# A change to a kernel

A Trainium2 kernel in Tile for eight cores. Each change is traced through the code before it is run; then its result is given, and at the end why.

## The reference

~~~python
import numpy as np
import jax
import jax.numpy as jnp
def _softmax(x, axis=-1):
    return jax.nn.softmax(x, axis=axis)
def _gelu(x):
    return jax.nn.gelu(x, approximate=True)
def _silu(x):
    return jax.nn.silu(x)
def _sigmoid(x):
    return jax.nn.sigmoid(x)
def _layernorm(x, axis=-1, eps=1e-05):
    m = jnp.mean(x, axis=axis, keepdims=True)
    v = jnp.var(x, axis=axis, keepdims=True)
    return (x - m) / jnp.sqrt(v + eps)
def _scatter_add(tgt, idx, src, axis=0):
    return tgt.at[idx].add(src)
def _segment_sum(src, seg, n):
    return jax.ops.segment_sum(src, seg, n)
kernel_name = 'mk_adj_preln_d1_adj_r2_4c57ce'
def setup_float32(seed: int=0):
    np.random.seed(seed)
    _w = jnp.asarray
    def _rec_inputs():
        import jax
        import jax.numpy as jnp
        _gk = jax.random.key(0)
        x = -0.0005207 + 1.001 * jax.random.normal(jax.random.fold_in(_gk, 1), (4096, 128), jnp.float32)
        _a = jax.random.bernoulli(jax.random.fold_in(_gk, 2), 0.00390625, (4096, 4096))
        _a = jnp.logical_or(_a, jnp.eye(4096, dtype=bool))
        _af = _a.astype(jnp.float32)
        _af = _af * jax.random.uniform(jax.random.fold_in(_gk, 3), (4096, 4096), jnp.float32, 0.05, 1)
        adj = _af
        return (x, adj)
    x, adj = _rec_inputs()
    def _L0_gnn_setup():
        import jax, jax.numpy as jnp
        import numpy as np
        N = 4096
        D = 128
        L = 3
        def _cxin_conv(x, a, eps, W, b):
            ax = a @ x
            h = ax + (1.0 + eps[0]) * ax
            for i in range(L):
                h = jax.nn.relu(h @ W[i].T + b[i])
            return h
        key = jax.random.key(0)
        ks = jax.random.split(key, 8)
        s = 1.0 / np.sqrt(D)
        return {'x1': jax.random.normal(ks[0], (N, D), jnp.float32), 'x2': jax.random.normal(ks[1], (N, D), jnp.float32), 'G1': jax.random.uniform(ks[2], (N, N), jnp.float32), 'G2': jax.random.uniform(ks[3], (N, N), jnp.float32), 'eps1': jnp.zeros((1,), jnp.float32), 'eps2': jnp.zeros((1,), jnp.float32), 'W1': jax.random.normal(ks[4], (L, D, D), jnp.float32) * s, 'b1': jnp.zeros((L, D), jnp.float32), 'W2': jax.random.normal(ks[5], (L, D, D), jnp.float32) * s, 'b2': jnp.zeros((L, D), jnp.float32), 'Wm': jax.random.normal(ks[6], (D, 2 * D), jnp.float32) * (1.0 / np.sqrt(2 * D)), 'bm': jnp.zeros((D,), jnp.float32)}
    _L0_gnn_all = _L0_gnn_setup()
    _L0_gnn_in = {k: v for k, v in _L0_gnn_all.items() if k in ('x2', 'eps1', 'eps2', 'W1', 'b1', 'W2', 'b2', 'Wm', 'bm')}
    del _L0_gnn_all
    return {'x': x, 'adj': adj, 'L0_gnn_x2': _L0_gnn_in['x2'], 'L0_gnn_eps1': _L0_gnn_in['eps1'], 'L0_gnn_eps2': _L0_gnn_in['eps2'], 'L0_gnn_W1': _L0_gnn_in['W1'], 'L0_gnn_b1': _L0_gnn_in['b1'], 'L0_gnn_W2': _L0_gnn_in['W2'], 'L0_gnn_b2': _L0_gnn_in['b2'], 'L0_gnn_Wm': _L0_gnn_in['Wm'], 'L0_gnn_bm': _L0_gnn_in['bm']}
def reference_float32(x, adj, L0_gnn_x2, L0_gnn_eps1, L0_gnn_eps2, L0_gnn_W1, L0_gnn_b1, L0_gnn_W2, L0_gnn_b2, L0_gnn_Wm, L0_gnn_bm):
    import jax
    import jax.numpy as jnp
    def _L0_gnn_ref(x1, x2, G1, G2, eps1, eps2, W1, b1, W2, b2, Wm, bm):
        import jax, jax.numpy as jnp
        import numpy as np
        N = 4096
        D = 128
        L = 3
        def _cxin_conv(x, a, eps, W, b):
            ax = a @ x
            h = ax + (1.0 + eps[0]) * ax
            for i in range(L):
                h = jax.nn.relu(h @ W[i].T + b[i])
            return h
        out1 = _cxin_conv(x1, G1, eps1, W1, b1)
        out2 = _cxin_conv(x2, G2, eps2, W2, b2)
        merged = jnp.concatenate((out1, out2), axis=1)
        return merged @ Wm.T + bm
    h = jnp.maximum(_layernorm(x, axis=-1), 0.0)
    x = x + _L0_gnn_ref(h, L0_gnn_x2, adj, adj, L0_gnn_eps1, L0_gnn_eps2, L0_gnn_W1, L0_gnn_b1, L0_gnn_W2, L0_gnn_b2, L0_gnn_Wm, L0_gnn_bm)
    return x
_drawn_inputs = setup_float32
def setup_float32(seed=0):
    import zlib
    import numpy as np
    out = dict(_drawn_inputs(seed))
    spreads = {'L0_gnn_b1': (0.0, 0.301), 'L0_gnn_b2': (0.0, 0.302), 'L0_gnn_bm': (0.0, 0.1)}
    factors = {}
    for name, (base, spread) in spreads.items():
        noise = np.random.default_rng([zlib.crc32(name.encode()), seed]).standard_normal(out[name].shape)
        drawn = base * np.exp(spread * noise) if base else spread * noise
        out[name] = jnp.asarray(drawn.astype(out[name].dtype))
    for name, factor in factors.items():
        out[name] = (out[name] * factor).astype(out[name].dtype)
    return out
def setup_inputs():
    return {k: jnp.asarray(v).astype(jnp.bfloat16) for k, v in setup_float32(0).items()}
def reference(**inputs):
    out = reference_float32(**{k: v.astype(jnp.float32) for k, v in inputs.items()})
    return jax.tree.map(lambda v: v.astype(jnp.bfloat16), out)
~~~

## The kernel

This version passes the check below.

~~~python
from concourse import mybir
import concourse.bass as bass
from concourse.kernels.custom_comms.operand import get_peer_info
from concourse.libnrt import PhysicalAddress, logical_to_physical_core_id
from concourse.masks import make_identity
BF16 = mybir.dt.bfloat16
F32 = mybir.dt.float32
ACTF = mybir.ActivationFunctionType
ALU = mybir.AluOpType
N, D, P = 4096, 128, 128
R = N // 8
IT = R // 32
NCH = 4
CJ = N // NCH
QJ = CJ // 4
ROWS = CJ // P
NB = ROWS // 2
H = R // 2
def core_at(arm, logical):
    return PhysicalAddress.from_phys(logical_to_physical_core_id(logical, arm.node_id_4), node_id=arm.node_id_4)
def input_shard_spec():
    ax = ("core_a", "core_b", "hbm")
    return {"adj": (ax, None)}
def kernel(tc, ins, outs):
    nc = tc.nc
    x, adj, x2 = ins["x"], ins["adj"], ins["L0_gnn_x2"]
    W = [ins["L0_gnn_W1"], ins["L0_gnn_W2"]]
    Bv = [ins["L0_gnn_b1"], ins["L0_gnn_b2"]]
    EPS = [ins["L0_gnn_eps1"], ins["L0_gnn_eps2"]]
    Wm, bm = ins["L0_gnn_Wm"], ins["L0_gnn_bm"]
    out = outs[0]
    pid = nc.sync.partition_id()
    import contextlib
    with contextlib.ExitStack() as st:
        pool = st.enter_context(tc.sbuf_pool(name="sbuf", bufs=1))
        psacc = st.enter_context(tc.psum_pool(name="psacc", bufs=1))
        psw = st.enter_context(tc.psum_pool(name="psw", bufs=4))
        every = pool.tile([P, 8, 4 * D], BF16, name="every")
        ident = pool.tile([P, P], BF16, name="ident")
        make_identity(nc, ident[:])
        adj_sb, x_sb, x2_sb = [], [], []
        for k in range(NCH):
            at = pool.tile([P, IT, QJ], BF16, name=f"adj{k}")
            xt = pool.tile([P, ROWS, D], BF16, name=f"x{k}")
            x2t = pool.tile([P, ROWS, D], BF16, name=f"x2{k}")
            nc.sync.dma_start(out=xt[:], in_=x[k * CJ:(k + 1) * CJ, :].rearrange("(p s) f -> p s f", p=P))
            nc.sync.dma_start(out=x2t[:], in_=x2[k * CJ:(k + 1) * CJ, :].rearrange("(p s) f -> p s f", p=P))
            for a in range(4):
                c0 = k * CJ + a * QJ
                nc.sync.dma_start(out=at[32 * a:32 * a + 32, :, :],
                                  in_=adj[:, c0:c0 + QJ].rearrange("(t r) j -> r t j", r=32))
            adj_sb.append(at); x_sb.append(xt); x2_sb.append(x2t)
        w_sb = pool.tile([P, 8, D], BF16, name="w_sb")
        for b in range(2):
            nc.gpsimd.dma_start(out=w_sb[:, 3 * b:3 * b + 3, :], in_=W[b][:, :, :].rearrange("l o d -> o l d"))
        nc.gpsimd.dma_start(out=w_sb[:, 6:8, :], in_=Wm[:, :].rearrange("o (t d) -> o t d", t=2))
        bcol = pool.tile([P, 2, 3], BF16, name="bcol")
        with nc.allow_non_contiguous_dma(reason="small bias columns"):
            for b in range(2):
                nc.gpsimd.dma_start(out=bcol[:, b, :], in_=Bv[b][:, :].rearrange("l d -> d l"))
        bf = pool.tile([P, 2, 3], F32, name="bf")
        nc.gpsimd.tensor_copy(bf[:], bcol[:])
        epsb = pool.tile([P, 2], BF16, name="epsb")
        for b in range(2):
            nc.gpsimd.dma_start(out=epsb[:, b:b + 1], in_=EPS[b][:].unsqueeze(0).to_broadcast([P, 1]))
        sc = pool.tile([P, 2], F32, name="sc")
        nc.gpsimd.tensor_scalar(sc[:], epsb[:], 2.0, None, op0=ALU.add)
        bmb = pool.tile([P, D], BF16, name="bmb")
        nc.gpsimd.dma_start(out=bmb[:], in_=bm[:].unsqueeze(0).to_broadcast([P, D]))
        xr = pool.tile([P, 4, D], BF16, name="xr")
        nc.sync.dma_start(out=xr[:].rearrange("p (h q) f -> p h (q f)", h=2), in_=x[bass.ds(pid * R, R), :].rearrange("(h p q) f -> p h (q f)", h=2, q=2))
        res = pool.tile([P, 4, D], F32, name="res")
        nc.gpsimd.tensor_tensor(out=res[:], in0=xr[:], in1=bmb[:].unsqueeze(1).to_broadcast([P, 4, D]), op=ALU.add)
        wT = pool.tile([P, 8, D], BF16, name="wT")
        for m in range(8):
            pt = psw.tile([P, D], BF16, name="pt", tag="w")
            nc.tensor.transpose(pt[:], w_sb[:, m, :], ident[:])
            nc.scalar.copy(out=wT[:, m, :], in_=pt[:])
        acc = [[psacc.tile([P, H], F32, name=f"acc{b}{h}") for h in range(2)] for b in range(2)]
        nc.gpsimd.memset(every[:], 0.0)
        epst = pool.tile([P, 1], F32, name="epst")
        nc.gpsimd.memset(epst[:], 1e-5)
        for k in range(NCH):
            aT = pool.tile([P, NB, R, 2], BF16, name=f"aT{k}")
            a32 = adj_sb[k][:].bitcast(F32)
            o32 = aT[:].rearrange("p b n t -> p (b n t)").bitcast(F32).rearrange("p (b n) -> p b n", b=NB)
            for b in range(NB):
                src = a32.rearrange("p t (c b) -> p t c b", b=NB)[:, :, :, b]
                nc.vector.transpose(o32[:, b, :].rearrange("p (t r) -> p t r", t=IT), src)
            stt = pool.tile([P, ROWS // 2, 6], F32, name=f"st{k}")
            for s in range(ROWS // 2):
                nc.vector.bn_stats(out=stt[:, s, :], in_=x_sb[k][:, 2 * s:2 * s + 2, :].rearrange("p s f -> p f s"))
            v = stt[:].rearrange("p s (t c) -> p (s t) c", t=2)
            rstd = pool.tile([P, ROWS], F32, name=f"rstd{k}")
            nc.scalar.activation(rstd[:], v[:, :, 2], ACTF.Sqrt, bias=epst[:], scale=1.0 / D)
            nc.vector.reciprocal(rstd[:], rstd[:])
            nb = pool.tile([P, ROWS], F32, name=f"nb{k}")
            nc.vector.scalar_tensor_tensor(out=nb[:], in0=v[:, :, 1], scalar=-1.0, in1=rstd[:], op0=ALU.mult, op1=ALU.mult)
            h = pool.tile([P, ROWS, D], BF16, name=f"h{k}")
            for s in range(ROWS):
                nc.scalar.activation(h[:, s, :], x_sb[k][:, s, :], ACTF.Relu, bias=nb[:, s:s + 1], scale=rstd[:, s:s + 1])
            for br, src in ((1, x2_sb[k]), (0, h)):
                for s in range(ROWS):
                    for hf in range(2):
                        nc.tensor.matmul(acc[br][hf][:], src[:, s, :],
                                         aT[:, s // 2, hf * H:(hf + 1) * H, s % 2],
                                         start=(k == 0 and s == 0), stop=(k == NCH - 1 and s == ROWS - 1))
        mine = pool.tile([P, 4, D], BF16, name="mine")
        for hf in range(2):
            cur = []
            for br in range(2):
                t = pool.tile([P, H], BF16, name=f"ax{br}{hf}")
                if br == 0:
                    nc.scalar.activation(t[:], acc[br][hf][:], ACTF.Copy, scale=sc[:, br:br + 1])
                else:
                    nc.vector.tensor_scalar(t[:], acc[br][hf][:], sc[:, br:br + 1], None, op0=ALU.mult)
                cur.append(t)
            for l in range(3):
                nxt = []
                for br in range(2):
                    pm = psw.tile([P, H], F32, name="pm", tag="w")
                    nc.tensor.matmul(pm[:], wT[:, 3 * br + l, :], cur[br][:], start=True, stop=True)
                    t = pool.tile([P, H], BF16, name=f"h{br}{hf}{l}")
                    if br == 0:
                        nc.scalar.activation(t[:], pm[:], ACTF.Relu, bias=bf[:, br, l:l + 1])
                    else:
                        nc.vector.tensor_scalar(t[:], pm[:], bf[:, br, l:l + 1], 0.0, op0=ALU.add, op1=ALU.max)
                    nxt.append(t)
                cur = nxt
            for q in range(2):
                po = psw.tile([P, D], F32, name="po", tag="w")
                for br in range(2):
                    nc.tensor.matmul(po[:], cur[br][:].rearrange("f (p q) -> f p q", q=2)[:, :, q], wT[:, 6 + br, :], start=(br == 0), stop=(br == 1))
                nc.vector.tensor_tensor(out=mine[:, 2 * hf + q, :], in0=po[:], in1=res[:, 2 * hf + q, :], op=ALU.add)
        for t in range(2):
            pass
        nc.sync.dma_start(out=out[0:R, :].rearrange("(h p q) f -> p h q f", h=2, q=2), in_=mine[:].rearrange("p (h q) f -> p h q f", h=2))
        with tc.collective(replica_groups=[list(range(8))], shared_outs=[every[:]], sems=1) as cc:
            (recv,) = cc.sems
            for arm in tc.SwitchCoreId([mybir.EngineType.Pool]):
                rank = arm.logical % 8
                root = arm.logical - rank
                peers = [core_at(arm, root + r) for r in range(8)]
                if rank:
                    to = get_peer_info(arm.pa, peers[0])
                    cc.remote_dma(every[:, rank, :], mine[:].rearrange("p t f -> p (t f)"), remote_sem=recv,
                                  pid=to.peer_pid, routing_id=to.peer_routing_id, dma_engine_mask=to.peer_dma_mask)
                else:
                    cc.wait_entry_barrier(synchronizes=[every[:]])
                    inc = sum(get_peer_info(peers[r], peers[0]).peer_dma_mask.bit_count() for r in range(1, 8))
                    cc.wait_inc(recv, inc, acquire=[every[:]])
        nc.sync.dma_start(out=out[R:, :].rearrange("(c h p q) f -> p (c h) (q f)", c=7, h=2, q=2),
                          in_=every[:, 1:, :].rearrange("p c (h z) -> p (c h) z", h=2))
~~~

## The check

Each version is built for the chip and then run in the instruction-level simulator with its race detector on. The run must end, and the outputs must be finite and agree with the reference within bounds. A version can fail by a data race, a semaphore race, a deadlock, NaN or inf, wrong values, a read of memory that it has not written, or a refusal by the build. The simulator fills memory that was never written with NaN and refuses most reads of bytes that still belong to an earlier tile. Tile gives a tile its slot at its first write; tiles of one tag take their slots in the order in which the code first writes them, while other ready work may be reordered; a deadlock over slots is found when the kernel is built.

## Change 1, to the kernel above

~~~diff
--- before.py
+++ after.py
@@ -1,3 +1,4 @@
+import contextlib
 from concourse import mybir
 import concourse.bass as bass
 from concourse.kernels.custom_comms.operand import get_peer_info
@@ -7,20 +8,22 @@
 F32 = mybir.dt.float32
 ACTF = mybir.ActivationFunctionType
 ALU = mybir.AluOpType
+ENG = mybir.EngineType
 N, D, P = 4096, 128, 128
 R = N // 8
-IT = R // 32
 NCH = 4
 CJ = N // NCH
 QJ = CJ // 4
-ROWS = CJ // P
-NB = ROWS // 2
-H = R // 2
+S = CJ // P
+NB = S // 2
+PIECES = [(0, 256), (256, 128), (384, 128)]
+PARTS = [(0, 384), (384, 128)]
+WARM = 9
+def input_shard_spec():
+    return {"adj": (("core_a", "core_b", "hbm"), None)}
 def core_at(arm, logical):
-    return PhysicalAddress.from_phys(logical_to_physical_core_id(logical, arm.node_id_4), node_id=arm.node_id_4)
-def input_shard_spec():
-    ax = ("core_a", "core_b", "hbm")
-    return {"adj": (ax, None)}
+    return PhysicalAddress.from_phys(
+        logical_to_physical_core_id(logical, arm.node_id_4), node_id=arm.node_id_4)
 def kernel(tc, ins, outs):
     nc = tc.nc
     x, adj, x2 = ins["x"], ins["adj"], ins["L0_gnn_x2"]
@@ -29,125 +32,241 @@
     EPS = [ins["L0_gnn_eps1"], ins["L0_gnn_eps2"]]
     Wm, bm = ins["L0_gnn_Wm"], ins["L0_gnn_bm"]
     out = outs[0]
-    pid = nc.sync.partition_id()
-    import contextlib
     with contextlib.ExitStack() as st:
         pool = st.enter_context(tc.sbuf_pool(name="sbuf", bufs=1))
         psacc = st.enter_context(tc.psum_pool(name="psacc", bufs=1))
         psw = st.enter_context(tc.psum_pool(name="psw", bufs=4))
-        every = pool.tile([P, 8, 4 * D], BF16, name="every")
+        every = pool.tile([P, 8, 4, D], BF16, name="every")
+        mine = pool.tile([P, 4, D], BF16, name="mine")
+        zero = pool.tile([P, 512], BF16, name="zero")
         ident = pool.tile([P, P], BF16, name="ident")
+        epst = pool.tile([P, 1], F32, name="epst")
+        nc.gpsimd.memset(epst[:], 1e-5)
+        nc.gpsimd.memset(zero[:], 0.0)
         make_identity(nc, ident[:])
-        adj_sb, x_sb, x2_sb = [], [], []
-        for k in range(NCH):
-            at = pool.tile([P, IT, QJ], BF16, name=f"adj{k}")
-            xt = pool.tile([P, ROWS, D], BF16, name=f"x{k}")
-            x2t = pool.tile([P, ROWS, D], BF16, name=f"x2{k}")
-            nc.sync.dma_start(out=xt[:], in_=x[k * CJ:(k + 1) * CJ, :].rearrange("(p s) f -> p s f", p=P))
-            nc.sync.dma_start(out=x2t[:], in_=x2[k * CJ:(k + 1) * CJ, :].rearrange("(p s) f -> p s f", p=P))
+        nc.gpsimd.memset(every[:], 0.0)
+        coll = st.enter_context(tc.collective(
+            replica_groups=[list(range(8))], shared_outs=[every[:]], sems=len(PARTS)))
+        xt = [pool.tile([P, S, D], BF16, name=f"x{k}") for k in range(NCH)]
+        x2t = [pool.tile([P, S, D], BF16, name=f"xx{k}") for k in range(NCH)]
+        ht = [pool.tile([P, S, D], BF16, name=f"h{k}") for k in range(NCH)]
+        at = [[pool.tile([P, n // 32, QJ], BF16, name=f"adj{k}_{i}") for i, (_, n) in enumerate(PIECES)]
+              for k in range(NCH)]
+        aT = [[pool.tile([P, NB, n, 2], BF16, name=f"aT{k}_{i}") for i, (_, n) in enumerate(PIECES)]
+              for k in range(NCH)]
+        w_sb = pool.tile([P, 8, D], BF16, name="w_sb")
+        wT = pool.tile([P, 8, D], BF16, name="wT")
+        bcol = pool.tile([P, 2, 3], BF16, name="bcol")
+        bf = pool.tile([P, 2, 3], F32, name="bf")
+        epsb = pool.tile([P, 2], BF16, name="epsb")
+        sc = pool.tile([P, 2], F32, name="sc")
+        bmb = pool.tile([P, D], BF16, name="bmb")
+        xr = pool.tile([P, 4, D], BF16, name="xr")
+        res = pool.tile([P, 4, D], F32, name="res")
+        scr = pool.tile([P, 1], F32, name="scr")
+        acc = [[psacc.tile([P, n], F32, name=f"acc{b}{i}") for i, (_, n) in enumerate(PARTS)] for b in range(2)]
+        def load_x(dst, src, k):
+            nc.sync.dma_start(out=dst[k][:], in_=src[k * CJ:(k + 1) * CJ, :].rearrange("(p s) f -> p s f", p=P))
+        def load_adj(k, i):
+            r0, n = PIECES[i]
             for a in range(4):
                 c0 = k * CJ + a * QJ
-                nc.sync.dma_start(out=at[32 * a:32 * a + 32, :, :],
-                                  in_=adj[:, c0:c0 + QJ].rearrange("(t r) j -> r t j", r=32))
-            adj_sb.append(at); x_sb.append(xt); x2_sb.append(x2t)
-        w_sb = pool.tile([P, 8, D], BF16, name="w_sb")
-        for b in range(2):
-            nc.gpsimd.dma_start(out=w_sb[:, 3 * b:3 * b + 3, :], in_=W[b][:, :, :].rearrange("l o d -> o l d"))
-        nc.gpsimd.dma_start(out=w_sb[:, 6:8, :], in_=Wm[:, :].rearrange("o (t d) -> o t d", t=2))
-        bcol = pool.tile([P, 2, 3], BF16, name="bcol")
+                nc.sync.dma_start(out=at[k][i][32 * a:32 * a + 32, :, :],
+                                  in_=adj[r0:r0 + n, c0:c0 + QJ].rearrange("(t r) j -> r t j", r=32))
+        def load_small():
+            for b in range(2):
+                nc.sync.dma_start(out=w_sb[:, 3 * b:3 * b + 3, :], in_=W[b][:, :, :].rearrange("l o d -> o l d"))
+            nc.sync.dma_start(out=w_sb[:, 6:8, :], in_=Wm[:, :].rearrange("o (t d) -> o t d", t=2))
+            pid = nc.sync.partition_id()
+            for r0, n in PARTS:
+                q = n // P
+                nc.sync.dma_start(out=xr[:, r0 // P:r0 // P + q, :],
+                                  in_=x[bass.ds(pid * R + r0, n), :].rearrange("(p q) f -> p q f", q=q))
         with nc.allow_non_contiguous_dma(reason="small bias columns"):
             for b in range(2):
                 nc.gpsimd.dma_start(out=bcol[:, b, :], in_=Bv[b][:, :].rearrange("l d -> d l"))
-        bf = pool.tile([P, 2, 3], F32, name="bf")
-        nc.gpsimd.tensor_copy(bf[:], bcol[:])
-        epsb = pool.tile([P, 2], BF16, name="epsb")
         for b in range(2):
             nc.gpsimd.dma_start(out=epsb[:, b:b + 1], in_=EPS[b][:].unsqueeze(0).to_broadcast([P, 1]))
-        sc = pool.tile([P, 2], F32, name="sc")
+        nc.gpsimd.dma_start(out=bmb[:], in_=bm[:].unsqueeze(0).to_broadcast([P, D]))
+        nc.gpsimd.tensor_copy(bf[:], bcol[:])
         nc.gpsimd.tensor_scalar(sc[:], epsb[:], 2.0, None, op0=ALU.add)
-        bmb = pool.tile([P, D], BF16, name="bmb")
-        nc.gpsimd.dma_start(out=bmb[:], in_=bm[:].unsqueeze(0).to_broadcast([P, D]))
-        xr = pool.tile([P, 4, D], BF16, name="xr")
-        nc.sync.dma_start(out=xr[:].rearrange("p (h q) f -> p h (q f)", h=2), in_=x[bass.ds(pid * R, R), :].rearrange("(h p q) f -> p h (q f)", h=2, q=2))
-        res = pool.tile([P, 4, D], F32, name="res")
-        nc.gpsimd.tensor_tensor(out=res[:], in0=xr[:], in1=bmb[:].unsqueeze(1).to_broadcast([P, 4, D]), op=ALU.add)
-        wT = pool.tile([P, 8, D], BF16, name="wT")
-        for m in range(8):
-            pt = psw.tile([P, D], BF16, name="pt", tag="w")
-            nc.tensor.transpose(pt[:], w_sb[:, m, :], ident[:])
-            nc.scalar.copy(out=wT[:, m, :], in_=pt[:])
-        acc = [[psacc.tile([P, H], F32, name=f"acc{b}{h}") for h in range(2)] for b in range(2)]
-        nc.gpsimd.memset(every[:], 0.0)
-        epst = pool.tile([P, 1], F32, name="epst")
-        nc.gpsimd.memset(epst[:], 1e-5)
-        for k in range(NCH):
-            aT = pool.tile([P, NB, R, 2], BF16, name=f"aT{k}")
-            a32 = adj_sb[k][:].bitcast(F32)
-            o32 = aT[:].rearrange("p b n t -> p (b n t)").bitcast(F32).rearrange("p (b n) -> p b n", b=NB)
+        def transposes(k, i):
+            r0, n = PIECES[i]
+            a32 = at[k][i][:].bitcast(F32).rearrange("p t (c b) -> p t c b", b=NB)
+            o32 = aT[k][i][:].rearrange("p b n t -> p (b n t)").bitcast(F32).rearrange("p (b t r) -> p b t r", b=NB, r=32)
             for b in range(NB):
-                src = a32.rearrange("p t (c b) -> p t c b", b=NB)[:, :, :, b]
-                nc.vector.transpose(o32[:, b, :].rearrange("p (t r) -> p t r", t=IT), src)
-            stt = pool.tile([P, ROWS // 2, 6], F32, name=f"st{k}")
-            for s in range(ROWS // 2):
-                nc.vector.bn_stats(out=stt[:, s, :], in_=x_sb[k][:, 2 * s:2 * s + 2, :].rearrange("p s f -> p f s"))
-            v = stt[:].rearrange("p s (t c) -> p (s t) c", t=2)
-            rstd = pool.tile([P, ROWS], F32, name=f"rstd{k}")
-            nc.scalar.activation(rstd[:], v[:, :, 2], ACTF.Sqrt, bias=epst[:], scale=1.0 / D)
-            nc.vector.reciprocal(rstd[:], rstd[:])
-            nb = pool.tile([P, ROWS], F32, name=f"nb{k}")
-            nc.vector.scalar_tensor_tensor(out=nb[:], in0=v[:, :, 1], scalar=-1.0, in1=rstd[:], op0=ALU.mult, op1=ALU.mult)
-            h = pool.tile([P, ROWS, D], BF16, name=f"h{k}")
-            for s in range(ROWS):
-                nc.scalar.activation(h[:, s, :], x_sb[k][:, s, :], ACTF.Relu, bias=nb[:, s:s + 1], scale=rstd[:, s:s + 1])
-            for br, src in ((1, x2_sb[k]), (0, h)):
-                for s in range(ROWS):
-                    for hf in range(2):
-                        nc.tensor.matmul(acc[br][hf][:], src[:, s, :],
-                                         aT[:, s // 2, hf * H:(hf + 1) * H, s % 2],
-                                         start=(k == 0 and s == 0), stop=(k == NCH - 1 and s == ROWS - 1))
-        mine = pool.tile([P, 4, D], BF16, name="mine")
-        for hf in range(2):
-            cur = []
-            for br in range(2):
-                t = pool.tile([P, H], BF16, name=f"ax{br}{hf}")
-                if br == 0:
-                    nc.scalar.activation(t[:], acc[br][hf][:], ACTF.Copy, scale=sc[:, br:br + 1])
-                else:
-                    nc.vector.tensor_scalar(t[:], acc[br][hf][:], sc[:, br:br + 1], None, op0=ALU.mult)
-                cur.append(t)
-            for l in range(3):
-                nxt = []
+                nc.vector.transpose(o32[:, b], a32[:, :, :, b])
+        rstd = [pool.tile([P, S], F32, name=f"rstd{k}") for k in range(NCH)]
+        nb = [pool.tile([P, S], F32, name=f"nb{k}") for k in range(NCH)]
+        stt = [pool.tile([P, S // 2, 6], F32, name=f"st{k}") for k in range(NCH)]
+        def ln_stats(k):
+            for s in range(S // 2):
+                nc.vector.bn_stats(out=stt[k][:, s, :], in_=xt[k][:, 2 * s:2 * s + 2, :].rearrange("p s f -> p f s"))
+            v = stt[k][:].rearrange("p s (t c) -> p (s t) c", t=2)
+            nc.scalar.activation(rstd[k][:], v[:, :, 2], ACTF.Sqrt, bias=epst[:], scale=1.0 / D)
+        def ln_finish(k):
+            v = stt[k][:].rearrange("p s (t c) -> p (s t) c", t=2)
+            nc.vector.reciprocal(rstd[k][:], rstd[k][:])
+            nc.vector.scalar_tensor_tensor(out=nb[k][:], in0=v[:, :, 1], scalar=-1.0, in1=rstd[k][:], op0=ALU.mult, op1=ALU.mult)
+            for s in range(S):
+                nc.scalar.activation(ht[k][:, s, :], xt[k][:, s, :], ACTF.Relu, bias=nb[k][:, s:s + 1], scale=rstd[k][:, s:s + 1])
+        started = set()
+        def gemm(k, i, br, last=False):
+            r0, n = PIECES[i]
+            part = 0 if r0 < PARTS[0][1] else 1
+            o = r0 - PARTS[part][0]
+            src = (ht if br == 0 else x2t)[k]
+            for s in range(S):
+                key = (br, part, o)
+                nc.tensor.matmul(acc[br][part][:, o:o + n], src[:, s, :], aT[k][i][:, s // 2, :, s % 2],
+                                 start=key not in started, stop=(k == NCH - 1 and s == S - 1),
+                                 skip_group_check=True)
+                started.add(key)
+        def w_transposes():
+            for m in range(8):
+                pt = psw.tile([P, D], BF16, name="pt", tag="w")
+                nc.tensor.transpose(pt[:], w_sb[:, m, :], ident[:])
+                nc.scalar.copy(out=wT[:, m, :], in_=pt[:])
+            nc.gpsimd.tensor_tensor(out=res[:], in0=xr[:], in1=bmb[:].unsqueeze(1).to_broadcast([P, 4, D]), op=ALU.add)
+        def mlp_steps(part):
+            r0, n = PARTS[part]
+            q = n // P
+            cur = [None, None]
+            def evac():
                 for br in range(2):
-                    pm = psw.tile([P, H], F32, name="pm", tag="w")
+                    t = pool.tile([P, n], BF16, name=f"ax{br}{part}")
+                    if br == 0:
+                        nc.scalar.activation(t[:], acc[br][part][:], ACTF.Copy, scale=sc[:, br:br + 1])
+                    else:
+                        nc.vector.tensor_scalar(t[:], acc[br][part][:], sc[:, br:br + 1], None, op0=ALU.mult)
+                    cur[br] = t
+            def layer(l):
+                for br in range(2):
+                    pm = psw.tile([P, n], F32, name="pm", tag="w")
                     nc.tensor.matmul(pm[:], wT[:, 3 * br + l, :], cur[br][:], start=True, stop=True)
-                    t = pool.tile([P, H], BF16, name=f"h{br}{hf}{l}")
+                    t = pool.tile([P, n], BF16, name=f"h{br}{part}{l}")
                     if br == 0:
                         nc.scalar.activation(t[:], pm[:], ACTF.Relu, bias=bf[:, br, l:l + 1])
                     else:
                         nc.vector.tensor_scalar(t[:], pm[:], bf[:, br, l:l + 1], 0.0, op0=ALU.add, op1=ALU.max)
-                    nxt.append(t)
-                cur = nxt
-            for q in range(2):
-                po = psw.tile([P, D], F32, name="po", tag="w")
-                for br in range(2):
-                    nc.tensor.matmul(po[:], cur[br][:].rearrange("f (p q) -> f p q", q=2)[:, :, q], wT[:, 6 + br, :], start=(br == 0), stop=(br == 1))
-                nc.vector.tensor_tensor(out=mine[:, 2 * hf + q, :], in0=po[:], in1=res[:, 2 * hf + q, :], op=ALU.add)
-        for t in range(2):
-            pass
-        nc.sync.dma_start(out=out[0:R, :].rearrange("(h p q) f -> p h q f", h=2, q=2), in_=mine[:].rearrange("p (h q) f -> p h q f", h=2))
-        with tc.collective(replica_groups=[list(range(8))], shared_outs=[every[:]], sems=1) as cc:
-            (recv,) = cc.sems
-            for arm in tc.SwitchCoreId([mybir.EngineType.Pool]):
+                    cur[br] = t
+            def merge():
+                po = psw.tile([P, q, D], F32, name="po", tag="w")
+                for j in range(q):
+                    for br in range(2):
+                        nc.tensor.matmul(po[:, j, :], cur[br][:].rearrange("f (p q) -> f p q", q=q)[:, :, j],
+                                         wT[:, 6 + br, :], start=(br == 0), stop=(br == 1))
+                nc.vector.tensor_tensor(out=mine[:, r0 // P:r0 // P + q, :], in0=po[:],
+                                        in1=res[:, r0 // P:r0 // P + q, :], op=ALU.add)
+            return [evac] + [lambda l=l: layer(l) for l in range(3)] + [merge]
+        def gather(part):
+            r0, n = PARTS[part]
+            q0, q = r0 // P, n // P
+            recv = coll.sems[part]
+            for arm in tc.SwitchCoreId([ENG.Pool]):
                 rank = arm.logical % 8
                 root = arm.logical - rank
                 peers = [core_at(arm, root + r) for r in range(8)]
                 if rank:
                     to = get_peer_info(arm.pa, peers[0])
-                    cc.remote_dma(every[:, rank, :], mine[:].rearrange("p t f -> p (t f)"), remote_sem=recv,
-                                  pid=to.peer_pid, routing_id=to.peer_routing_id, dma_engine_mask=to.peer_dma_mask)
+                    coll.remote_dma(every[:, rank, q0:q0 + q, :], mine[:, q0:q0 + q, :], remote_sem=recv,
+                                    pid=to.peer_pid, routing_id=to.peer_routing_id, dma_engine_mask=to.peer_dma_mask)
                 else:
-                    cc.wait_entry_barrier(synchronizes=[every[:]])
+                    coll.wait_entry_barrier(synchronizes=[every[:]])
                     inc = sum(get_peer_info(peers[r], peers[0]).peer_dma_mask.bit_count() for r in range(1, 8))
-                    cc.wait_inc(recv, inc, acquire=[every[:]])
-        nc.sync.dma_start(out=out[R:, :].rearrange("(c h p q) f -> p (c h) (q f)", c=7, h=2, q=2),
-                          in_=every[:, 1:, :].rearrange("p c (h z) -> p (c h) z", h=2))
+                    coll.wait_inc(recv, inc, acquire=[every[:, 1:, q0:q0 + q, :]])
+        def store(part):
+            r0, n = PARTS[part]
+            q0, q = r0 // P, n // P
+            o = out[:, :].rearrange("(c r) f -> c r f", c=8)[:, r0:r0 + n, :].rearrange("c (p q) f -> p c (q f)", q=q)
+            nc.sync.dma_start(out=o[:, 1:, :], in_=every[:, 1:, q0:q0 + q, :].rearrange("p c q f -> p c (q f)"))
+        def store_own(part):
+            r0, n = PARTS[part]
+            q0, q = r0 // P, n // P
+            nc.sync.dma_start(out=out[r0:r0 + n, :].rearrange("(p q) f -> p (q f)", q=q),
+                              in_=mine[:, q0:q0 + q, :].rearrange("p q f -> p (q f)"))
+        with tc.manual_schedule(engines={ENG.PE, ENG.Activation, ENG.DVE, ENG.SP}):
+            load_x(xt, x, 0)
+            load_x(x2t, x2, 0)
+            load_adj(0, 0)
+            load_x(xt, x, 1)
+            load_adj(0, 1)
+            load_adj(0, 2)
+            load_x(x2t, x2, 1)
+            load_adj(1, 0)
+            load_x(xt, x, 2)
+            load_adj(1, 1)
+            load_adj(1, 2)
+            load_x(x2t, x2, 2)
+            load_adj(2, 0)
+            load_x(xt, x, 3)
+            load_adj(2, 1)
+            load_adj(2, 2)
+            load_x(x2t, x2, 3)
+            load_small()
+            load_adj(3, 0)
+            load_adj(3, 1)
+            load_adj(3, 2)
+            nc.scalar.activation(scr[:], epst[:], ACTF.Sqrt)
+            wp = psw.tile([P, 512], F32, name="wp", tag="w")
+            for _ in range(WARM):
+                nc.tensor.matmul(wp[:], zero[:, 0:P], zero[:], start=True, stop=True)
+            ln_stats(0)
+            transposes(0, 0)
+            ln_finish(0)
+            gemm(0, 0, 1)
+            gemm(0, 0, 0)
+            ln_stats(1)
+            transposes(0, 1)
+            transposes(0, 2)
+            ln_finish(1)
+            for br in (1, 0):
+                gemm(0, 1, br)
+                gemm(0, 2, br)
+            transposes(1, 0)
+            ln_stats(2)
+            gemm(1, 0, 1)
+            gemm(1, 0, 0)
+            transposes(1, 1)
+            transposes(1, 2)
+            ln_finish(2)
+            for br in (1, 0):
+                gemm(1, 1, br)
+                gemm(1, 2, br)
+            transposes(2, 0)
+            ln_stats(3)
+            gemm(2, 0, 1)
+            gemm(2, 0, 0)
+            transposes(2, 1)
+            transposes(2, 2)
+            ln_finish(3)
+            for br in (1, 0):
+                gemm(2, 1, br)
+                gemm(2, 2, br)
+            w_transposes()
+            transposes(3, 0)
+            gemm(3, 0, 1)
+            gemm(3, 0, 0)
+            transposes(3, 1)
+            gemm(3, 1, 1)
+            gemm(3, 1, 0)
+            m0, m1 = mlp_steps(0), mlp_steps(1)
+            m0[0]()
+            transposes(3, 2)
+            gemm(3, 2, 1)
+            gemm(3, 2, 0)
+            m0[1]()
+            m1[0]()
+            m0[2]()
+            m1[1]()
+            m0[3]()
+            m1[2]()
+            m0[4]()
+            m1[3]()
+            m1[4]()
+            store_own(0)
+            store_own(1)
+        gather(0)
+        gather(1)
+        store(0)
+        store(1)
~~~

### Trace

1. Hunks in the diff's order.
 - Constants: `PIECES` splits the 512 rows into 256, 128 and 128. `PARTS` splits them into 384 and 128. `S` replaces `ROWS`.
 - Tiles: `every` becomes 4-D, `zero` and `scr` are new, and `at` and `aT` are split by piece. `acc[b][i]` becomes [128,384] and [128,128] F32.
 - The collective is opened early with two semaphores.
 - Loads: weights and `xr` move to the SP queue, and `xr` takes a new row order.
 - Layer norm is split into `ln_stats` and `ln_finish`.
 - `gemm` gains a `started` set and `skip_group_check=True`.
 - The MLP, gather and store run per part, inside and after a `manual_schedule`.

2. Does PSUM fit? `psacc` holds four names at one bank each: 384 × 4 = 1536 bytes and 128 × 4 = 512 bytes, each padded to one bank. `psw` has tag `w` with 4 slots. The largest `w` tile is `wp`, 512 × 4 = 2048 bytes. The total is 4 + 4 = 8 banks, which is exactly the PSUM.

3. Is SBUF at risk? Per partition, `at` takes 4 × 8192 bytes and `aT` takes 4 × 8192. `xt`, `x2t` and `ht` take 8192 each, and so does `every`. That is near 100 KiB, far below the limit.

4. Do the transposes keep their shapes? For piece 0, `at` is [128, 8, 256] bf16, or [128, 8, 128] as F32, split as c=32, b=4. `a32[:, :, :, b]` is [128, 8, 32]. `o32` has 4 × 256 words viewed as (b=4, t=8, r=32), so `o32[:, b]` is [128, 8, 32]. For pieces 1 and 2, t is 4. The word pairs columns 2b and 2b+1 of each 8-column group, and `aT[k][i][:, s // 2, :, s % 2]` picks column s. It matches `(p s)` in `load_x`: partition 32a+c holds row 256a+8c+s of the chunk.

5. Are the layer-norm values written before use? `ln_finish(1)` precedes `gemm(1, 0, 0)`, `ln_finish(2)` precedes `gemm(2, 0, 0)`, and `ln_finish(3)` precedes `gemm(3, 0, 0)`. On ACT, the Sqrt of `ln_stats(k)` always stands before the Relus of `ln_finish(k)`, and it needs only `bn_stats` standing earlier on DVE. No crossed wait appears.

6. How do the flags act in the shared accumulator? `key = (br, part, o)`, and `start=key not in started`. `PIECES[0]` gives part 0, o=0, columns 0–255. `PIECES[1]` has r0=256, below 384, so it gives part 0, o=256, columns 256–383. Both lie in `acc[br][0]`, the same 2 KiB bank. `PIECES[2]` gives part 1, o=0, a bank of its own. The question is whether two starts in one bank can harm each other.

7. First trips for br=1. `gemm(0, 0, 1)`, s=0: the key (1,0,0) is new, so start is true. The bank's bits clear, then columns 0–255 are written and their bits set. For s=1..7 start is false and the sums accumulate. Columns 0–255 now hold the chunk 0 sum.
 `gemm(0, 1, 1)`, s=0: the key (1,0,256) is new, so start is true again. The Trainium skill, under PSUM, states that such a matmul clears the bits of the whole 2 KiB bank over the quadrants written, whichever bytes it writes, and leaves the data. Columns 0–255 keep their sums but lose their bits.

8. Next trip: `gemm(1, 0, 1)`, s=0. The key (1,0,0) is in `started`, so start is false. The bits of columns 0–255 are clear, so the matmul overwrites, and the chunk 0 sum is lost. From s=1 on, sums accumulate again. Chunks 2 and 3 add normally, since no later start touches the bank.
 br=0 runs the same course: `gemm(0, 0, 0)` precedes `gemm(0, 1, 0)` and `gemm(1, 0, 0)` follows. PE order is fixed, and matmuls complete in program order, so nothing averts it. Columns 256–383 and part 1 are whole.

9. Does anything raise an error first? `skip_group_check=True` is passed, and its name points to a group check being set aside. PSUM itself raises none; the skill says that such a lost partial sum shows only against a reference. The values stay finite.

10. How large is the loss? Each core's rows 0–255 lose the adjacency sum over 1024 of 4096 columns. The density is about 1/256, so roughly 4 of 17 entries go, sometimes including the diagonal. That is about a quarter of `ax`, in both branches, through three layers, on half of the output rows. No rounding bound covers this.

11. The `merge` groups: for each j, start then one accumulating matmul. Group j is complete when j+1's start clears the bits, and data stays. That closes.

12. Row order: part 0 has q=3. `xr`, `mine` and both stores use row r0 + p·q + j, and `(p q)` on `cur` agrees. Consistent.

13. Slots of `w`: `wp`, eight `pt`, then `pm` and `po`. Each `pm` is read by ACT or DVE before four more are demanded, in the interleaved order m0[1], m1[0], m0[2], m1[1]. `wp` has no reader, so it releases after the last warm matmul. No cycle shows.

14. The gather: each part has its own `coll.sems[part]`, and the increment sum covers seven senders. `wait_entry_barrier` is called twice on rank 0; the builder's treatment of that is not printed, and the Trainium skill does not say. `acquire` covers just the slices that `store(part)` reads.

15. Weighing: the lost chunk 0 sum is certain on every schedule. The repeated entry barrier is only an open point. The forecast is a run that ends with finite, wrong values.

Verdict before the run: it gives wrong values (chance of passing: 6 in 100).

### Result

The version gave wrong values.

~~~text
AssertionError: relative error 2.112117e-01 > 2e-2
assert 0.21121172571299815 < 0.02
~~~

## Trying a fix

Steps 7 and 8 found this fault: the relative error 2.112117e-01 against 2e-2 is the lost chunk 0 sum, brought about by `key = (br, part, o)`. A repair can leave one start per accumulator bank, on the first matmul issued there.

~~~diff
--- before.py
+++ after.py
@@ -118,5 +118,5 @@
             src = (ht if br == 0 else x2t)[k]
             for s in range(S):
-                key = (br, part, o)
+                key = (br, part)
                 nc.tensor.matmul(acc[br][part][:, o:o + n], src[:, s, :], aT[k][i][:, s // 2, :, s % 2],
                                  start=key not in started, stop=(k == NCH - 1 and s == S - 1),
~~~

Only `gemm(0, 0, br)` at s=0 now starts part 0's bank. It clears all its bits, so `gemm(0, 1, br)` at s=0 overwrites columns 256–383 and later matmuls add; part 1 still starts in `gemm(0, 2, br)`. PE order is fixed by `manual_schedule`, and no tile or bank is added. The risk left is a second value fault hidden by the first, in row order or in the gather; the run having reached the comparison makes a race or deadlock unlikely. Chance of passing: 93 in 100.

The patched version passed the check.

The run confirms that one start per accumulator bank suffices for this check; the patched version was not run on a chip. The patch cures the fault: matmuls, order, tiles and slots are unchanged, and only which matmul carries `start` differs, so nothing of the change is given up. Writing `start=(k == 0 and s == 0 and o == 0)` would also do. The check tested the other hunks only together.

## Why change 1 failed

The rule that decides the case is in the Trainium skill on PSUM: a start clears the written bits of the whole 2 KiB bank over the quadrants written, and keeps the data. A later matmul without start overwrites where the bit is clear.

The kernel before the change was safe because each `acc{b}{h}` was a tile, hence a bank, of its own, with one start at k=0, s=0.

A chip would be harmed too: the skill reports the overwrite as measured, with no error raised. The failing version was not run on a chip.

The trace in hindsight. The forecast before the failing run was right, by the real cause; steps 6 to 8 decided it and hold. The recount agrees: 8 banks, 96 KiB for the large tiles, about 4 of 17 entries lost, half of the rows.

One clause of step 1 is false: the kernel above already loaded `xr` with `nc.sync.dma_start`, so of the two only the weights moved to the SP queue. The forecast does not rest on that clause.

Step 9 read `skip_group_check=True` by its name only; the failing run reached the comparison, so no build check stopped it. Step 14 left the second `wait_entry_barrier` open. The patched version keeps both calls and passes, so they do not fail this check; the calls were not tried on a chip. The slots of step 13, `wp` included, are kept as well.

To carry over. When a change lets several column ranges of one PSUM bank accumulate across interleaved matmul groups, check whether a later range's start falls between an earlier range's accumulating matmuls: on the quadrants it writes it clears the bits of the whole bank, not only of its own columns.
